# A change to a kernel

A Trainium2 kernel in Tile. Each change is traced through the code before it is run; then its result is given, and at the end why.

## The reference

~~~python
import numpy as np
import jax
import jax.numpy as jnp
def _softmax(x, axis=-1):
    return jax.nn.softmax(x, axis=axis)
def _gelu(x):
    return jax.nn.gelu(x, approximate=True)
def _silu(x):
    return jax.nn.silu(x)
def _sigmoid(x):
    return jax.nn.sigmoid(x)
def _layernorm(x, axis=-1, eps=1e-05):
    m = jnp.mean(x, axis=axis, keepdims=True)
    v = jnp.var(x, axis=axis, keepdims=True)
    return (x - m) / jnp.sqrt(v + eps)
def _scatter_add(tgt, idx, src, axis=0):
    return tgt.at[idx].add(src)
def _segment_sum(src, seg, n):
    return jax.ops.segment_sum(src, seg, n)
kernel_name = 'mk_prb_d1_jaxref_r4_628b53'
def setup_inputs(seed: int=0):
    np.random.seed(seed)
    _w = jnp.asarray
    def _L0_attn_setup():
        import jax, jax.numpy as jnp
        import numpy as np
        import math
        E = 512
        H = 16
        D = E // H
        def _alibi_slopes(n):
            def pow2_slopes(n):
                start = 2 ** (-2 ** (-(math.log2(n) - 3)))
                return [start * start ** i for i in range(n)]
            if math.log2(n).is_integer():
                return pow2_slopes(n)
            c = 2 ** math.floor(math.log2(n))
            return pow2_slopes(c) + _alibi_slopes(2 * c)[::2][:n - c]
        def _alibi_bias(seq_len):
            slopes = jnp.asarray(_alibi_slopes(H), dtype=jnp.float32)
            pos = jnp.arange(seq_len)
            rel = jnp.abs(pos[None, :] - pos[:, None]).astype(jnp.float32)
            return -slopes[:, None, None] * rel[None, :, :]
        key = jax.random.key(seed)
        ks = jax.random.split(key, 5)
        B, S = (2, 512)
        scale = 1.0 / math.sqrt(E)
        x = jax.random.normal(ks[0], (B, S, E), dtype=jnp.float32)
        Wq = jax.random.normal(ks[1], (E, E), dtype=jnp.float32) * scale
        Wk = jax.random.normal(ks[2], (E, E), dtype=jnp.float32) * scale
        Wv = jax.random.normal(ks[3], (E, E), dtype=jnp.float32) * scale
        Wo = jax.random.normal(ks[4], (E, E), dtype=jnp.float32) * scale
        z = jnp.zeros((E,), dtype=jnp.float32)
        return {'x': x, 'Wq': Wq, 'bq': z, 'Wk': Wk, 'bk': z, 'Wv': Wv, 'bv': z, 'Wo': Wo, 'bo': z}
    _L0_attn_in = _L0_attn_setup()
    def _L0_ffn_setup():
        import jax, jax.numpy as jnp
        import numpy as np
        TOP_K = 2
        key = jax.random.key(seed)
        k1, k2, k3, k4 = jax.random.split(key, 4)
        B, S, H, I, E = (2, 256, 512, 352, 8)
        hidden_states = jax.random.normal(k1, (B, S, H), dtype=jnp.float32)
        gate_w = jax.random.normal(k2, (E, H), dtype=jnp.float32) * (1.0 / np.sqrt(H))
        w1 = jax.random.normal(k3, (E, 2 * I, H), dtype=jnp.float32) * (1.0 / np.sqrt(H))
        w2 = jax.random.normal(k4, (E, H, I), dtype=jnp.float32) * (1.0 / np.sqrt(I))
        return {'hidden_states': hidden_states, 'gate_w': gate_w, 'w1': w1, 'w2': w2}
    _L0_ffn_in = _L0_ffn_setup()
    _d = {'L0_attn_x': _L0_attn_in['x'], 'L0_attn_Wq': _L0_attn_in['Wq'], 'L0_attn_bq': _L0_attn_in['bq'], 'L0_attn_Wk': _L0_attn_in['Wk'], 'L0_attn_bk': _L0_attn_in['bk'], 'L0_attn_Wv': _L0_attn_in['Wv'], 'L0_attn_bv': _L0_attn_in['bv'], 'L0_attn_Wo': _L0_attn_in['Wo'], 'L0_attn_bo': _L0_attn_in['bo'], 'L0_ffn_gate_w': _L0_ffn_in['gate_w'], 'L0_ffn_w1': _L0_ffn_in['w1'], 'L0_ffn_w2': _L0_ffn_in['w2']}
    _x0 = _d['L0_attn_x']
    _d['L0_attn_x'] = jax.random.normal(jax.random.fold_in(jax.random.key(seed), 1), (4, 1024, 512), dtype=_x0.dtype)
    del _x0
    return _d
def reference(L0_attn_x, L0_attn_Wq, L0_attn_bq, L0_attn_Wk, L0_attn_bk, L0_attn_Wv, L0_attn_bv, L0_attn_Wo, L0_attn_bo, L0_ffn_gate_w, L0_ffn_w1, L0_ffn_w2):
    def _L0_attn_ref(x, Wq, bq, Wk, bk, Wv, bv, Wo, bo):
        import jax, jax.numpy as jnp
        import numpy as np
        import math
        E = 512
        H = 16
        D = E // H
        def _alibi_slopes(n):
            def pow2_slopes(n):
                start = 2 ** (-2 ** (-(math.log2(n) - 3)))
                return [start * start ** i for i in range(n)]
            if math.log2(n).is_integer():
                return pow2_slopes(n)
            c = 2 ** math.floor(math.log2(n))
            return pow2_slopes(c) + _alibi_slopes(2 * c)[::2][:n - c]
        def _alibi_bias(seq_len):
            slopes = jnp.asarray(_alibi_slopes(H), dtype=jnp.float32)
            pos = jnp.arange(seq_len)
            rel = jnp.abs(pos[None, :] - pos[:, None]).astype(jnp.float32)
            return -slopes[:, None, None] * rel[None, :, :]
        B, S, _ = x.shape
        def proj(W, b):
            return (x @ W.T + b).reshape(B, S, H, D).transpose(0, 2, 1, 3)
        q = proj(Wq, bq)
        k = proj(Wk, bk)
        v = proj(Wv, bv)
        scores = jnp.einsum('bhqd,bhkd->bhqk', q, k) / math.sqrt(D)
        causal = jnp.triu(jnp.ones((S, S), dtype=bool), k=1)
        scores = jnp.where(causal[None, None], -jnp.inf, scores)
        scores = scores + _alibi_bias(S)[None]
        probs = jax.nn.softmax(scores, axis=-1)
        out = jnp.einsum('bhqk,bhkd->bhqd', probs, v)
        out = out.transpose(0, 2, 1, 3).reshape(B, S, E)
        return out @ Wo.T + bo
    def _L0_ffn_ref(hidden_states, gate_w, w1, w2):
        import jax, jax.numpy as jnp
        import numpy as np
        TOP_K = 2
        B, S, H = hidden_states.shape
        E = gate_w.shape[0]
        T = B * S
        x = hidden_states.reshape(T, H)
        logits = jnp.einsum('th,eh->te', x, gate_w)
        probs = jax.nn.softmax(logits, axis=-1)
        topw, sel = jax.lax.top_k(probs, TOP_K)
        topw = topw / jnp.sum(topw, axis=-1, keepdims=True)
        combine = jnp.zeros((T, E), dtype=x.dtype).at[jnp.arange(T)[:, None], sel].add(topw)
        gate_up = jnp.einsum('th,eoh->eto', x, w1)
        g, u = jnp.split(gate_up, 2, axis=-1)
        act = jax.nn.silu(g) * u
        expert_out = jnp.einsum('eti,ehi->eth', act, w2)
        out = jnp.einsum('eth,te->th', expert_out, combine)
        return out.reshape(B, S, H)
    x = L0_attn_x
    xn = _layernorm(x, axis=-1)
    x = x + _L0_attn_ref(xn, L0_attn_Wq, L0_attn_bq, L0_attn_Wk, L0_attn_bk, L0_attn_Wv, L0_attn_bv, L0_attn_Wo, L0_attn_bo) + _L0_ffn_ref(xn, L0_ffn_gate_w, L0_ffn_w1, L0_ffn_w2)
    return x
_drawn_inputs = setup_inputs
def setup_inputs(seed=0):
    import zlib
    import numpy as np
    out = dict(_drawn_inputs(seed))
    spreads = {'L0_attn_bq': (0.0, 0.389),
     'L0_attn_bk': (0.0, 0.8),
     'L0_attn_bv': (0.0, 0.1),
     'L0_attn_bo': (0.0, 0.1)}
    factors = {}
    for name, (base, spread) in spreads.items():
        noise = np.random.default_rng([zlib.crc32(name.encode()), seed]).standard_normal(out[name].shape)
        drawn = base * np.exp(spread * noise) if base else spread * noise
        out[name] = jnp.asarray(drawn.astype(out[name].dtype))
    for name, factor in factors.items():
        out[name] = (out[name] * factor).astype(out[name].dtype)
    return out
~~~

## The kernel

This version passes the check below. Lines that stand in the diff are not repeated here, as marked.

~~~python
import math
from contextlib import ExitStack
import concourse.bass as bass
import concourse.tile as tile
from concourse import mybir
# ... lines 6 to 11 stand in the diff
PSUM = bass.MemoryType.PSUM
P = 128
EPS = 1e-5
MASKED = 1e30
HUGE = 3e38
def alibi_slopes(n):
    start = 2 ** (-(2 ** (-(math.log2(n) - 3))))
    return [start * start**i for i in range(n)]
@with_exitstack
def kernel_body(
    ctx: ExitStack,
    tc: tile.TileContext,
    x: bass.AP,
    wqT: bass.AP,
    bq: bass.AP,
    wkT: bass.AP,
    bk: bass.AP,
    wvT: bass.AP,
    bv: bass.AP,
    woT: bass.AP,
    bo: bass.AP,
    gateT: bass.AP,
    w1T: bass.AP,
    w2T: bass.AP,
    out: bass.AP,
    B: int,
):
    nc = tc.nc
    T, E = x.shape
    S = T // B
    H = 16
    D = E // H
    HC = P // D
# ... lines 45 to 67 stand in the diff
    nc.scalar.dma_start(gate_sb, gateT.rearrange("(c p) n -> p c n", p=P))
    bq_sb = const.tile([P, NC], F32, tag="bq", name="bq_sb")
    bk_sb = const.tile([P, NC], F32, tag="bk", name="bk_sb")
    nc.scalar.dma_start(bq_sb, bq.rearrange("(c p) -> p c", p=P))
    nc.scalar.dma_start(bk_sb, bk.rearrange("(c p) -> p c", p=P))
    bv_sb = const.tile([P, E], F32, tag="bv", name="bv_sb")
    bo_sb = const.tile([P, E], F32, tag="bo", name="bo_sb")
    nc.scalar.dma_start(bv_sb, bv.partition_broadcast(P))
    nc.scalar.dma_start(bo_sb, bo.partition_broadcast(P))
    qscale = const.tile([P, NC], F32, tag="qscale", name="qscale")
    for h in range(H):
        p0 = (h % HC) * D
        nc.gpsimd.memset(
            qscale[p0 : p0 + D, h // HC : h // HC + 1], -1.0 / (math.sqrt(D) * slopes[h])
        )
    logits = const.tile([P, NT, NE], F32, tag="logits", name="logits")
    with tc.tile_pool(name="ln", bufs=3) as ln, tc.tile_pool(
# ... lines 85 to 119 stand in the diff
        for t in range(NT):
            nc.vector.max(top[:, t, :], logits[:, t, :])
            nc.vector.max_index(idx[:, t, :], top[:, t, :], logits[:, t, :])
        idf = ln.tile([P, NT, 2], F32, tag="idf", name="idf", bufs=1)
        nc.vector.tensor_copy(idf, idx[:, :, 0:2])
        iota = ln.tile([P, NE], F32, tag="iota", name="iota", bufs=1)
        nc.gpsimd.iota(
            iota, pattern=[[1, NE]], base=0, channel_multiplier=0, allow_small_or_imprecise_dtypes=True
        )
        ex = ln.tile([P, NT, 1], F32, tag="ex", name="ex", bufs=1)
        share = ln.tile([P, NT, 2], F32, tag="share", name="share", bufs=1)
        nc.vector.tensor_tensor(ex, top[:, :, 1:2], top[:, :, 0:1], ALU.subtract)
        nc.scalar.activation(ex, ex, AF.Exp)
        nc.vector.tensor_scalar(share[:, :, 0:1], ex, 1.0, None, ALU.add)
        nc.vector.reciprocal(share[:, :, 0:1], share[:, :, 0:1])
        nc.vector.tensor_tensor(share[:, :, 1:2], share[:, :, 0:1], ex, ALU.mult)
        pick = ln.tile([P, NT, NE], F32, tag="pick", name="pick", bufs=1)
        for j, dst in enumerate((comb, pick)):
            nc.vector.tensor_tensor(
                dst,
                iota.unsqueeze(1).to_broadcast([P, NT, NE]),
                idf[:, :, j : j + 1].to_broadcast([P, NT, NE]),
                ALU.is_equal,
            )
            nc.vector.tensor_tensor(
                dst, dst, share[:, :, j : j + 1].to_broadcast([P, NT, NE]), ALU.mult
            )
# ... lines 147 to 157 stand in the diff
            pattern=[[-1, S]],
            base=S - P,
            channel_multiplier=1,
            allow_small_or_imprecise_dtypes=True,
        )
        nc.gpsimd.affine_select(
            out=rel,
            in_=rel,
            compare_op=ALU.is_ge,
            fill=MASKED,
            base=S - P,
# ... lines 169 to 359 stand in the diff
                y = ps_y.tile([P, E], F32, tag="y", name=f"ye_{e}_{t}")
                for f, (_, m) in enumerate(FCH):
                    nc.tensor.matmul(
                        y,
                        lhsT=act[:m, f, n * P : (n + 1) * P],
                        rhs=w2[:m, f, :],
                        start=(f == 0),
# ... lines 367 to 376 stand in the diff
            w2 = we.tile([P, NF, E], F32, tag="w2", name=f"w2_{e}")
            nc.sync.dma_start(w1, w1T[e].rearrange("(c p) f -> p c f", p=P))
# ... lines 379 to 385 stand in the diff
                    pu = ps_u.tile([P, TB], F32, tag="u", name=f"pu_{e}_{tb}_{f}")
                    for ps, w0 in ((pg, f0), (pu, FI + f0)):
                        for c in range(NC):
# ... lines 389 to 395 stand in the diff
                    sg = mo.tile([P, TB], F32, tag="sg", name=f"sg_{e}_{tb}_{f}", bufs=3)
                    nc.scalar.activation(sg[:m, :], pg[:m, :], AF.Silu)
                    nc.vector.tensor_tensor(act[:m, f, :], sg[:m, :], pu[:m, :], ALU.mult)
                if pending is not None:
                    down(*pending)
                pending = (e, tb, act, w2)
        down(*pending)
def kernel(**inputs):
    import numpy as _np
    import concourse.bacc as _bacc
    import concourse.tile as _tile
    from concourse import mybir as _mybir
    from concourse.bass_utils import run_bass_kernel_spmd as _run
    x = _np.asarray(inputs["L0_attn_x"])
    B, S, E = x.shape
    def turned(name):
        a = _np.asarray(inputs[name])
        return _np.ascontiguousarray(_np.swapaxes(a, -1, -2))
    laid = {
        "x": _np.ascontiguousarray(x.reshape(B * S, E)),
        "wqT": turned("L0_attn_Wq"),
        "bq": _np.ascontiguousarray(inputs["L0_attn_bq"]),
        "wkT": turned("L0_attn_Wk"),
        "bk": _np.ascontiguousarray(inputs["L0_attn_bk"]),
        "wvT": turned("L0_attn_Wv"),
        "bv": _np.ascontiguousarray(inputs["L0_attn_bv"]),
        "woT": turned("L0_attn_Wo"),
        "bo": _np.ascontiguousarray(inputs["L0_attn_bo"]),
        "gateT": turned("L0_ffn_gate_w"),
        "w1T": turned("L0_ffn_w1"),
        "w2T": turned("L0_ffn_w2"),
    }
    nc = _bacc.Bacc("TRN2", target_bir_lowering=False, num_devices=1)
    arrays, args = {}, []
    for name, a in laid.items():
        arrays[f"in_{name}"] = a
        args.append(
            nc.dram_tensor(f"in_{name}", a.shape, _mybir.dt.from_np(a.dtype), kind="ExternalInput").ap()
        )
    args.append(nc.dram_tensor("out_0", (B * S, E), F32, kind="ExternalOutput").ap())
    with _tile.TileContext(nc) as tc:
        kernel_body(tc, *args, B=B)
    r = _run(nc, [arrays], core_ids=[0])
    return r.results[0]["out_0"].reshape(B, S, E)
~~~

## The check

Each version is built for the chip and then run in the instruction-level simulator with its race detector on. The run must end, and the outputs must be finite and agree with the reference within bounds. A version can fail by a data race, a semaphore race, a deadlock, NaN or inf, wrong values, a read of memory that it has not written, or a refusal by the build. The simulator fills memory that was never written with NaN and refuses most reads of bytes that still belong to an earlier tile. Tile gives a tile its slot at its first write; tiles of one tag take their slots in the order in which the code first writes them, while other ready work may be reordered; a deadlock over slots is found when the kernel is built.

## Change 1, to the kernel above

~~~diff
--- before.py
+++ after.py
@@ -6,6 +6,7 @@
 from concourse.masks import make_identity
 from concourse._compat import with_exitstack
 F32 = mybir.dt.float32
+BF16 = mybir.dt.bfloat16
 U32 = mybir.dt.uint32
 AF = mybir.ActivationFunctionType
 ALU = mybir.AluOpType
@@ -45,23 +46,27 @@
     NC = E // P
     NT = T // P
     ST = S // P
+    QB = 512
+    NQ = S // QB
+    QT = QB // P
     NE = gateT.shape[1]
     FI = w2T.shape[1]
     slopes = alibi_slopes(H)
     const = ctx.enter_context(tc.tile_pool(name="const", bufs=1))
-    acc = const.tile([P, NT, E], F32, tag="acc", name="acc")
-    xnT = const.tile([P, NC, T], F32, tag="xnT", name="xnT")
+    dram = ctx.enter_context(tc.tile_pool(name="dram", bufs=1, space=bass.MemoryType.DRAM))
+    xn_d = [
+        dram.tile([P, NC, LGT * P], F32, name=f"xn_d{g}")
+        for LGT in (4,)
+        for g in range(NT // LGT)
+    ]
+    acc_d = [dram.tile([P, E], F32, name=f"acc_d{t}") for t in range(NT)]
     comb = const.tile([P, NT, NE], F32, tag="comb", name="comb")
     ident = const.tile([P, P], F32, tag="ident", name="ident")
+    identb = const.tile([P, P], BF16, tag="identb", name="identb")
     LG = 4
     x_t = x.rearrange("(g n p) e -> g p n e", p=P, n=LG)
-    for g in range(NT // LG):
-        for n in range(LG) if g == 0 else [None]:
-            src, dst = x_t[g], acc[:, g * LG : (g + 1) * LG, :]
-            if n is not None:
-                src, dst = src[:, n, :], dst[:, n, :]
-            nc.sync.dma_start(dst, src)
     make_identity(nc, ident)
+    nc.vector.tensor_copy(identb, ident)
     eps = const.tile([P, 1], F32, tag="eps", name="eps")
     nc.gpsimd.memset(eps, EPS)
     gate_sb = const.tile([P, NC, NE], F32, tag="gate", name="gate_sb")
@@ -85,35 +90,42 @@
         name="ln_ps", bufs=3, space=PSUM
     ) as ln_ps, tc.tile_pool(name="lg_ps", bufs=2, space=PSUM) as lg_ps:
         for g in range(NT // LG):
+            xg = ln.tile([P, LG, E], F32, tag="xg", name=f"xg{g}")
+            for n in range(LG) if g == 0 else [None]:
+                s_, d_ = x_t[g], xg
+                if n is not None:
+                    s_, d_ = s_[:, n, :], d_[:, n, :]
+                nc.sync.dma_start(d_, s_)
             mv = ln.tile([P, LG, 2], F32, tag="mv", name=f"mv{g}")
             for n in range(LG):
                 t = g * LG + n
                 stats = ln.tile([P, 6], F32, tag="stats", name=f"stats{t}")
-                nc.vector.bn_stats(stats, acc[:, t, :])
+                nc.vector.bn_stats(stats, xg[:, n, :])
                 nc.vector.bn_aggr(mv[:, n, :], stats)
             rstd = ln.tile([P, LG, 1], F32, tag="rstd", name=f"rstd{g}")
             nc.scalar.activation(rstd, mv[:, :, 1:2], AF.Sqrt, bias=eps)
             nc.vector.reciprocal(rstd, rstd)
             plg = lg_ps.tile([P, LG, NE], F32, tag="plg", name=f"plg{g}")
+            xnT = ln.tile([P, NC, LG * P], F32, tag="xnT", name=f"xnT{g}")
             for n in range(LG):
                 t = g * LG + n
                 xn = ln.tile([P, E], F32, tag="xn", name=f"xn{t}")
                 nc.vector.tensor_scalar(
-                    xn, acc[:, t, :], mv[:, n, 0:1], rstd[:, n, :], ALU.subtract, ALU.mult
-                )
-                nc.gpsimd.tensor_tensor(acc[:, t, :], acc[:, t, :], bo_sb, ALU.add)
+                    xn, xg[:, n, :], mv[:, n, 0:1], rstd[:, n, :], ALU.subtract, ALU.mult
+                )
                 ptr = ln_ps.tile([P, NC, P], F32, tag="ptr", name=f"ptr{t}")
                 for c in range(NC):
                     nc.tensor.transpose(ptr[:, c, :], xn[:, c * P : (c + 1) * P], ident)
-                nc.scalar.copy(xnT[:, :, t * P : (t + 1) * P], ptr)
+                nc.scalar.copy(xnT[:, :, n * P : (n + 1) * P], ptr)
                 for c in range(NC):
                     nc.tensor.matmul(
                         plg[:, n, :],
-                        lhsT=xnT[:, c, t * P : (t + 1) * P],
+                        lhsT=xnT[:, c, n * P : (n + 1) * P],
                         rhs=gate_sb[:, c, :],
                         start=(c == 0),
                         stop=(c == NC - 1),
                     )
+            nc.gpsimd.dma_start(xn_d[g], xnT)
             nc.vector.tensor_copy(logits[:, g * LG : (g + 1) * LG, :], plg)
         top = ln.tile([P, NT, 8], F32, tag="top", name="top", bufs=1)
         idx = ln.tile([P, NT, 8], U32, tag="idx", name="idx", bufs=1)
@@ -147,11 +159,10 @@
         nc.vector.tensor_tensor(comb, comb, pick, ALU.add)
     with ExitStack() as actx:
         wp = actx.enter_context(tc.tile_pool(name="wp", bufs=1))
-        qkv = actx.enter_context(tc.tile_pool(name="qkv", bufs=2))
-        sp = actx.enter_context(tc.tile_pool(name="sp", bufs=3))
-        ps_s = actx.enter_context(tc.tile_pool(name="ps_s", bufs=2, space=PSUM))
-        ps_t = actx.enter_context(tc.tile_pool(name="ps_t", bufs=2, space=PSUM))
-        ps_m = actx.enter_context(tc.tile_pool(name="ps_m", bufs=2, space=PSUM))
+        qkv = actx.enter_context(tc.tile_pool(name="qkv", bufs=1))
+        sp = actx.enter_context(tc.tile_pool(name="sp", bufs=2))
+        ps_s = actx.enter_context(tc.tile_pool(name="ps_s", bufs=6, space=PSUM))
+        ps_o = actx.enter_context(tc.tile_pool(name="ps_o", bufs=1, space=PSUM))
         rel = wp.tile([P, S], F32, tag="rel", name="rel")
         nc.gpsimd.iota(
             rel,
@@ -169,191 +180,295 @@
             pattern=[[-1, S]],
             channel_multiplier=1,
         )
-        weights = {}
-        def load_weights(c):
+        NK = ST
+        place = wp.tile([P, NK], F32, tag="place", name="place")
+        nc.gpsimd.iota(
+            place,
+            pattern=[[P, NK]],
+            base=-(S - QB),
+            channel_multiplier=1,
+            allow_small_or_imprecise_dtypes=True,
+        )
+        kbias = wp.tile([P, H, NK], F32, tag="kbias", name="kbias")
+        for h in range(H):
+            nc.gpsimd.tensor_scalar(kbias[:, h, :], place, slopes[h], None, ALU.mult)
+        qplace = wp.tile([P, QT, HC], F32, tag="qplace", name="qplace")
+        nc.gpsimd.iota(
+            qplace,
+            pattern=[[P, QT], [0, HC]],
+            base=0,
+            channel_multiplier=1,
+            allow_small_or_imprecise_dtypes=True,
+        )
+        ones_b = wp.tile([P, P], BF16, tag="ones_b", name="ones_b")
+        nc.gpsimd.memset(ones_b, 1.0)
+        ones_f = wp.tile([P, D], F32, tag="ones_f", name="ones_f")
+        nc.gpsimd.memset(ones_f, 1.0)
+        terms = []
+        for k in range(2):
+            t3 = wp.tile([P, QT, HC, D], BF16, tag=f"terms{k}", name=f"terms{k}")
+            nc.gpsimd.memset(t3, 0.0)
+            terms.append(t3)
+        wv_sb = wp.tile([P, NC, E], F32, tag="wv", name="wv_sb")
+        wo_sb = wp.tile([P, NC, E], F32, tag="wo", name="wo_sb")
+        nc.sync.dma_start(wv_sb, wvT.rearrange("(i p) o -> p i o", p=P))
+        nc.sync.dma_start(wo_sb, woT.rearrange("(i p) o -> p i o", p=P))
+        units = [(b, c) for b in range(B) for c in range(NC)]
+        xnT, qs, ks, vs, oTs, mTs = {}, {}, {}, {}, {}, {}
+        def load_x(b):
+            for s in range(NQ):
+                t = qkv.tile([P, NC, QB], F32, tag="xnT", name=f"xnT_{b}_{s}", bufs=3)
+                nc.sync.dma_start(t, xn_d[b * NQ + s])
+                xnT[b, s] = t
+        def qk_pieces(b, c):
             cols = slice(c * P, (c + 1) * P)
-            ws = []
-            for name, w in (("wq", wqT), ("wk", wkT), ("wv", wvT)):
-                t = wp.tile([P, NC, P], F32, tag=name, name=f"{name}{c}")
+            if c == 0:
+                load_x(b)
+            ws = {}
+            for name, w in (("q", wqT), ("k", wkT)):
+                t = wp.tile([P, NC, P], F32, tag=f"w{name}", name=f"w{name}_{b}_{c}", bufs=2)
                 nc.sync.dma_start(t, w[:, cols].rearrange("(i p) o -> p i o", p=P))
-                ws.append(t)
-            wo = wp.tile([P, E], F32, tag="wo", name=f"wo{c}", bufs=2)
-            nc.sync.dma_start(wo, woT[cols, :])
-            weights[c] = (*ws, wo)
-        groups = [(c, b) for c in range(NC) for b in range(B)]
-        heads = {}
-        def project(c, b):
-            if b == 0:
-                load_weights(c)
-            wq, wk, wv, _ = weights[c]
-            qT = qkv.tile([P, S], F32, tag="qT", name=f"qT_{c}_{b}")
-            kT = qkv.tile([P, S], F32, tag="kT", name=f"kT_{c}_{b}")
-            v = qkv.tile([P, ST, HC, D + 1], F32, tag="v", name=f"v_{c}_{b}")
-            nc.gpsimd.memset(v[:, :, :, D : D + 1], 1.0)
-            heads[c, b] = (qT, kT, v)
-            def qk_piece(which, w, dst, s0, n):
-                ps = ps_m.tile([P, 512], F32, tag="m", name=f"p{which}_{c}_{b}_{s0}")
+                ws[name] = t
+            def piece(which, s):
+                ps = ps_s.tile([P, QB], F32, tag="s", name=f"p{which}_{b}_{c}_{s}")
                 for i in range(NC):
                     nc.tensor.matmul(
-                        ps[:, :n],
-                        lhsT=w[:, i, :],
-                        rhs=xnT[:, i, b * S + s0 : b * S + s0 + n],
+                        ps,
+                        lhsT=ws[which][:, i, :],
+                        rhs=xnT[b, s][:, i, :],
                         start=(i == 0),
                         stop=(i == NC - 1),
                     )
+                dst = qkv.tile([P, QB], F32, tag=which, name=f"{which}_{b}_{c}_{s}", bufs=5)
                 if which == "q":
                     nc.vector.tensor_scalar(
-                        dst[:, s0 : s0 + n],
-                        ps[:, :n],
-                        bq_sb[:, c : c + 1],
-                        qscale[:, c : c + 1],
-                        ALU.add,
-                        ALU.mult,
-                    )
+                        dst, ps, bq_sb[:, c : c + 1], qscale[:, c : c + 1], ALU.add, ALU.mult
+                    )
+                    qs[b, c, s] = dst
                 else:
-                    nc.scalar.activation(
-                        dst[:, s0 : s0 + n], ps[:, :n], AF.Identity, bias=bk_sb[:, c : c + 1]
-                    )
-            def v_piece(t0, n):
-                ps = ps_m.tile([P, 4, P], F32, tag="m", name=f"pv_{c}_{b}_{t0}")
-                for t in range(n):
-                    tok = b * S + (t0 + t) * P
-                    for i in range(NC):
-                        nc.tensor.matmul(
-                            ps[:, t, :],
-                            lhsT=xnT[:, i, tok : tok + P],
-                            rhs=wv[:, i, :],
-                            start=(i == 0),
-                            stop=(i == NC - 1),
-                        )
-                for t in range(n):
-                    nc.vector.tensor_tensor(
-                        v[:, t0 + t, :, 0:D],
-                        ps[:, t, :].rearrange("p (h d) -> p h d", d=D),
-                        bv_sb[:, c * P : (c + 1) * P].rearrange("p (h d) -> p h d", d=D),
-                        ALU.add,
-                    )
-            for s0 in range(0, S, 512):
-                n = min(512, S - s0)
-                yield lambda s0=s0, n=n: qk_piece("q", wq, qT, s0, n)
-                yield lambda s0=s0, n=n: qk_piece("k", wk, kT, s0, n)
-            for t0 in range(0, ST, 4):
-                yield lambda t0=t0: v_piece(t0, min(4, ST - t0))
-        n_evacuated = 0
-        def evacuate(dst, src):
-            nonlocal n_evacuated
-            n_evacuated += 1
-            if n_evacuated % 2:
-                nc.scalar.copy(dst, src)
-            else:
-                nc.vector.tensor_copy(dst, src)
-        probs, sums = {}, {}
-        def scores(u):
-            c, b, i, h = u
-            qT, kT, _ = heads[c, b]
+                    nc.scalar.activation(dst, ps, AF.Identity, bias=bk_sb[:, c : c + 1])
+                    ks[b, c, s] = dst
+            return [lambda w=w, s=s: piece(w, s) for s in range(NQ) for w in "qk"]
+        def v_pieces(b):
+            def piece(t):
+                ps = ps_s.tile([P, E], F32, tag="s", name=f"pv_{b}_{t}")
+                for i in range(NC):
+                    nc.tensor.matmul(
+                        ps,
+                        lhsT=xnT[b, t // QT][:, i, (t % QT) * P : (t % QT + 1) * P],
+                        rhs=wv_sb[:, i, :],
+                        start=(i == 0),
+                        stop=(i == NC - 1),
+                    )
+                v = qkv.tile([P, E], F32, tag="v", name=f"v_{b}_{t}", bufs=12)
+                nc.vector.tensor_tensor(v, ps, bv_sb, ALU.add)
+                vs[b, t] = v
+            return [lambda t=t: piece(t) for t in range(ST)]
+        def out_pieces(b):
+            def piece(i):
+                t = b * ST + i
+                xr = sp.tile([P, E], F32, tag="xr", name=f"xr{t}")
+                nc.sync.dma_start(xr, x[t * P : (t + 1) * P, :])
+                nc.gpsimd.tensor_tensor(xr, xr, bo_sb, ALU.add)
+                y = ps_s.tile([P, E], F32, tag="s", name=f"y{t}")
+                for c in range(NC):
+                    nc.tensor.matmul(
+                        y,
+                        lhsT=oTs[b, c, i // QT][:, (i % QT) * P : (i % QT + 1) * P],
+                        rhs=wo_sb[:, c, :],
+                        start=(c == 0),
+                        stop=(c == NC - 1),
+                    )
+                nc.vector.tensor_tensor(xr, y, xr, ALU.add)
+                nc.sync.dma_start(acc_d[t], xr)
+            return [lambda i=i: piece(i) for i in range(ST)]
+        M_GROUPS = [
+            (s, i, k0)
+            for s in range(NQ)
+            for i in range(s * QT, (s + 1) * QT)
+            for k0 in range(0, (i + 1) * P, QB)
+        ]
+        S_GROUPS = [(s, j) for s in range(NQ) for j in range((s + 1) * QT)]
+        leasts = {}
+        def largest(b, c, g):
+            s, i, k0 = M_GROUPS[g]
             L = (i + 1) * P
-            r = slice(h * D, (h + 1) * D)
-            ps = ps_s.tile([P, S], F32, tag="s", name=f"s_{c}_{b}_{i}_{h}")
-            for k0 in range(0, L, 512):
-                k1 = min(L, k0 + 512)
+            n = min(QB, L - k0)
+            pss = []
+            for h in range(HC):
+                r = slice(h * D, (h + 1) * D)
+                ps = ps_s.tile([P, QB], F32, tag="s", name=f"m_{b}_{c}_{g}_{h}")
                 nc.tensor.matmul(
-                    ps[:, k0:k1],
-                    lhsT=qT[r, i * P : (i + 1) * P],
-                    rhs=kT[r, k0:k1],
+                    ps[:, :n],
+                    lhsT=qs[b, c, s][r, (i % QT) * P : (i % QT + 1) * P],
+                    rhs=ks[b, c, k0 // QB][r, :n],
                     start=True,
                     stop=True,
                 )
-            slope = slopes[c * HC + h]
-            pr = sp.tile([P, S], F32, tag="pr", name=f"pr_{c}_{b}_{i}_{h}")
-            least = sp.tile([P, 1], F32, tag="least", name=f"least_{c}_{b}_{i}_{h}", bufs=4)
-            nc.vector.tensor_tensor_reduce(
-                out=pr[:, :L],
-                in0=ps[:, :L],
-                in1=rel[:, S - L :],
-                scale=slope,
-                scalar=HUGE,
-                op0=ALU.add,
-                op1=ALU.min,
-                accum_out=least,
-            )
-            nc.scalar.activation(pr[:, :L], pr[:, :L], AF.Exp, bias=least, scale=-1.0)
-            probs[u] = pr
-        def values(u):
-            c, b, i, h = u
-            v = heads[c, b][2]
-            pr = probs.pop(u)
-            if h == 0:
-                sums[c, b, i] = ps_m.tile([P, HC, D + 1], F32, tag="m", name=f"o_{c}_{b}_{i}")
-            o = sums[c, b, i]
-            for j0 in range(0, i + 1, 4):
-                n = min(4, i + 1 - j0)
-                pt = ps_t.tile([P, 4, P], F32, tag="t", name=f"pt_{c}_{b}_{i}_{h}_{j0}")
-                for j in range(n):
-                    nc.tensor.transpose(
-                        pt[:, j, :], pr[:, (j0 + j) * P : (j0 + j + 1) * P], ident
-                    )
-                prT = sp.tile([P, 4, P], F32, tag="prT", name=f"prT_{c}_{b}_{i}_{h}_{j0}", bufs=4)
-                evacuate(prT[:, :n, :], pt[:, :n, :])
-                for j in range(n):
+                pss.append(ps)
+            if k0 == 0 and i % QT == 0:
+                leasts[s] = sp.tile([P, NQ, QT, HC], F32, tag="least", name=f"l_{b}_{c}_{s}")
+            lt = leasts[s]
+            for h in range(HC):
+                junk = sp.tile([P, QB], BF16, tag="junk", name=f"junk_{b}_{c}_{g}_{h}")
+                nc.vector.tensor_tensor_reduce(
+                    out=junk[:, :n],
+                    in0=pss[h][:, :n],
+                    in1=rel[:, S - L + k0 : S - L + k0 + n],
+                    scale=1.0,
+                    scalar=HUGE if k0 == 0 else lt[:, k0 // QB - 1, i % QT, h : h + 1],
+                    op0=ALU.add,
+                    op1=ALU.min,
+                    accum_out=lt[:, k0 // QB, i % QT, h : h + 1],
+                )
+            if i % QT == QT - 1 and k0 + n == L:
+                finish_largest(b, c, s)
+        def finish_largest(b, c, s):
+            lt = leasts.pop(s)[:, s]
+            t3 = terms[s % 2]
+            f = sp.tile([P, QT, HC], F32, tag="f", name=f"f_{b}_{c}_{s}")
+            nc.vector.tensor_tensor(f, qplace, lt, ALU.subtract)
+            for k in range(3):
+                nc.vector.tensor_copy(t3[:, :, :, k], f)
+                if k < 2:
+                    nc.vector.tensor_tensor(f, f, t3[:, :, :, k], ALU.subtract)
+            pt = ps_s.tile([P, QT, P], BF16, tag="s", name=f"pt_{b}_{c}_{s}")
+            for i in range(QT):
+                nc.tensor.transpose(
+                    pt[:, i, :], t3[:, i].rearrange("p h d -> p (h d)"), identb
+                )
+            mT = sp.tile([P, QT, P], BF16, tag="mT", name=f"mT_{b}_{c}_{s}", bufs=3)
+            nc.vector.tensor_copy(mT, pt)
+            mTs[b, c, s] = mT.rearrange("p i q -> p (i q)")
+        probs = {}
+        def scores(b, c, g):
+            s, j = S_GROUPS[g]
+            q0 = max(j * P - s * QB, 0)
+            n = QB - q0
+            pss = []
+            for h in range(HC):
+                r = slice(h * D, (h + 1) * D)
+                ps = ps_s.tile([P, QB], F32, tag="s", name=f"s_{b}_{c}_{g}_{h}")
+                nc.tensor.matmul(
+                    ps[:, :n],
+                    lhsT=ks[b, c, j // QT][r, (j % QT) * P : (j % QT + 1) * P],
+                    rhs=qs[b, c, s][r, q0:],
+                    start=True,
+                    stop=False,
+                )
+                pss.append(ps)
+            for h in range(HC):
+                nc.tensor.matmul(
+                    pss[h][:, :n],
+                    lhsT=ones_b[h * D : h * D + 3, :],
+                    rhs=mTs[b, c, s][h * D : h * D + 3, q0:],
+                    start=False,
+                    stop=True,
+                )
+            prs = []
+            for h in range(HC):
+                hh = c * HC + h
+                pr = sp.tile([P, QB], F32, tag="pr", name=f"pr_{b}_{c}_{g}_{h}", bufs=10)
+                d = j + (NK - QT) - s * QT
+                nc.scalar.activation(
+                    pr[:, :n],
+                    pss[h][:, :n],
+                    AF.Exp,
+                    bias=kbias[:, hh, d : d + 1],
+                    scale=-slopes[hh],
+                )
+                if j * P >= s * QB:
+                    nc.gpsimd.affine_select(
+                        out=pr[:, :P],
+                        in_=pr[:, :P],
+                        compare_op=ALU.is_ge,
+                        fill=0.0,
+                        base=0,
+                        pattern=[[1, P]],
+                        channel_multiplier=-1,
+                    )
+                prs.append(pr)
+            probs[b, c, g] = prs
+        def values(b, c, g):
+            s, j = S_GROUPS[g]
+            q0 = max(j * P - s * QB, 0)
+            n = QB - q0
+            prs = probs.pop((b, c, g))
+            if j == 0:
+                oTs[b, c, s] = (
+                    ps_o.tile([P, QB], F32, tag="o", name=f"o_{b}_{c}_{s}"),
+                    ps_o.tile([P, QB], F32, tag="sum", name=f"sum_{b}_{c}_{s}"),
+                )
+            o, sm = oTs[b, c, s]
+            last = j == (s + 1) * QT - 1
+            for dst in (o, sm):
+                for h in range(HC):
+                    col = c * P + h * D
                     nc.tensor.matmul(
-                        o[:, h, :],
-                        lhsT=prT[:, j, :],
-                        rhs=v[:, j0 + j, h, :],
-                        start=(j0 + j == 0),
-                        stop=(j0 + j == i),
-                    )
-        def output(c, b, i):
-            o = sums.pop((c, b, i))
-            inv = sp.tile([P, HC, 1], F32, tag="inv", name=f"inv_{c}_{b}_{i}", bufs=2)
-            nc.vector.reciprocal(inv, o[:, :, D : D + 1])
-            on = sp.tile([P, P], F32, tag="on", name=f"on_{c}_{b}_{i}", bufs=2)
-            nc.vector.tensor_tensor(
-                on.rearrange("p (h d) -> p h d", d=D),
-                o[:, :, 0:D],
-                inv.to_broadcast([P, HC, D]),
-                ALU.mult,
-            )
-            pt = ps_m.tile([P, P], F32, tag="m", name=f"pot_{c}_{b}_{i}")
-            nc.tensor.transpose(pt, on, ident)
-            oT = sp.tile([P, P], F32, tag="oT", name=f"oT_{c}_{b}_{i}", bufs=2)
-            nc.scalar.copy(oT, pt)
-            y = ps_m.tile([P, E], F32, tag="m", name=f"y_{c}_{b}_{i}")
-            nc.tensor.matmul(y, lhsT=oT, rhs=weights[c][3], start=True, stop=True)
-            t = b * ST + i
-            nc.vector.tensor_tensor(acc[:, t, :], y, acc[:, t, :], ALU.add)
-        for piece in project(*groups[0]):
+                        dst[h * D : (h + 1) * D, q0:],
+                        lhsT=vs[b, j][:, col : col + D] if dst is o else ones_f,
+                        rhs=prs[h][:, :n],
+                        start=(j == 0),
+                        stop=last,
+                        skip_group_check=True,
+                    )
+            if last:
+                inv = sp.tile([P, QB], F32, tag="inv", name=f"inv_{b}_{c}_{s}")
+                nc.vector.reciprocal(inv, sm)
+                oT = sp.tile([P, QB], F32, tag="oT", name=f"oT_{b}_{c}_{s}", bufs=10)
+                nc.vector.tensor_tensor(oT, o, inv, ALU.mult)
+                oTs[b, c, s] = oT
+        for piece in qk_pieces(*units[0]) + v_pieces(0)[:QT]:
             piece()
-        waiting, ended = [], []
-        def advance(keep):
-            while len(waiting) > keep:
-                u = waiting.pop(0)
-                values(u)
-                if ended:
-                    output(*ended.pop(0))
-                if u[3] == HC - 1:
-                    ended.append(u[:3])
-        for n, (c, b) in enumerate(groups):
-            pieces = list(project(*groups[n + 1])) if n + 1 < len(groups) else []
-            for i in range(ST):
-                for h in range(HC):
-                    scores((c, b, i, h))
-                    waiting.append((c, b, i, h))
-                    advance(2)
-                    if h == 1 and pieces:
-                        pieces.pop(0)()
-            for piece in pieces:
-                piece()
-        advance(0)
-        for done in ended:
-            output(*done)
+        late_v = v_pieces(0)[QT:]
+        NG = len(S_GROUPS)
+        assert NG == len(M_GROUPS)
+        todo = qk_pieces(*units[1])
+        for g in range(NG):
+            largest(*units[0], g)
+            if g % 3 == 0 and todo:
+                todo.pop(0)()
+        for piece in todo:
+            piece()
+        behind = None
+        out_todo = []
+        for n, (b, c) in enumerate(units):
+            todo = late_v + out_todo
+            late_v, out_todo = [], []
+            if n + 2 < len(units):
+                todo += qk_pieces(*units[n + 2])
+            if c == NC - 1 and b + 1 < B:
+                vp = v_pieces(b + 1)
+                todo += vp[:QT]
+                late_v = vp[QT:]
+            for g in range(NG):
+                scores(b, c, g)
+                if behind is not None:
+                    values(*behind)
+                behind = (b, c, g)
+                if n + 1 < len(units):
+                    largest(*units[n + 1], g)
+                take = -(-len(todo) // (NG - g))
+                for _ in range(take):
+                    todo.pop(0)()
+            if c == NC - 1:
+                values(*behind)
+                behind = None
+                out_todo = out_pieces(b)
+        for piece in out_todo:
+            piece()
     FCH = [(f, min(P, FI - f)) for f in range(0, FI, P)]
     NF = len(FCH)
     TB = 512
-    with tc.tile_pool(name="we", bufs=2) as we, tc.tile_pool(name="mo", bufs=2) as mo, tc.tile_pool(
-        name="ps_g", bufs=2, space=PSUM
-    ) as ps_g, tc.tile_pool(name="ps_u", bufs=2, space=PSUM) as ps_u, tc.tile_pool(
-        name="ps_y", bufs=4, space=PSUM
-    ) as ps_y:
+    with tc.tile_pool(name="big", bufs=1) as big, tc.tile_pool(name="we", bufs=2) as we, tc.tile_pool(
+        name="mo", bufs=2
+    ) as mo, tc.tile_pool(name="ps_g", bufs=2, space=PSUM) as ps_g, tc.tile_pool(
+        name="ps_u", bufs=2, space=PSUM
+    ) as ps_u, tc.tile_pool(name="ps_y", bufs=4, space=PSUM) as ps_y:
+        accs = [big.tile([P, E], F32, tag=f"acc{t}", name=f"acc{t}") for t in range(NT)]
+        xts = [
+            big.tile([P, NC, TB], F32, tag=f"xt{tb}", name=f"xt{tb}") for tb in range(T // TB)
+        ]
         def down(e, tb, act, w2):
             for n in range(TB // P):
                 t = tb * (TB // P) + n
@@ -367,10 +482,10 @@
                         stop=(f == NF - 1),
                     )
                 nc.vector.scalar_tensor_tensor(
-                    acc[:, t, :], y, comb[:, t, e : e + 1], acc[:, t, :], ALU.mult, ALU.add
+                    accs[t], y, comb[:, t, e : e + 1], accs[t], ALU.mult, ALU.add
                 )
                 if e == NE - 1:
-                    nc.sync.dma_start(out[t * P : (t + 1) * P, :], acc[:, t, :])
+                    nc.sync.dma_start(out[t * P : (t + 1) * P, :], accs[t])
         pending = None
         for e in range(NE):
             w1 = we.tile([P, NC, 2 * FI], F32, tag="w1", name=f"w1_{e}")
@@ -379,7 +494,11 @@
             for f, (f0, m) in enumerate(FCH):
                 nc.sync.dma_start(w2[:m, f, :], w2T[e, f0 : f0 + m, :])
             for tb in range(T // TB):
-                toks = slice(tb * TB, (tb + 1) * TB)
+                if e == 0:
+                    nc.sync.dma_start(xts[tb], xn_d[tb])
+                    for n in range(TB // P):
+                        t = tb * (TB // P) + n
+                        nc.scalar.dma_start(accs[t], acc_d[t])
                 act = mo.tile([P, NF, TB], F32, tag="act", name=f"act_{e}_{tb}")
                 for f, (f0, m) in enumerate(FCH):
                     pg = ps_g.tile([P, TB], F32, tag="g", name=f"pg_{e}_{tb}_{f}")
@@ -389,7 +508,7 @@
                             nc.tensor.matmul(
                                 ps[:m, :],
                                 lhsT=w1[:, c, w0 : w0 + m],
-                                rhs=xnT[:, c, toks],
+                                rhs=xts[tb][:, c, :],
                                 start=(c == 0),
                                 stop=(c == NC - 1),
                             )
~~~

### Trace

1. Hunks in order.
 - The `BF16` name is added.
 - `acc` and `xnT` leave SBUF for the DRAM tiles `xn_d` (8) and `acc_d` (32). `identb` is added.
 - The layer norm loads `xg`, builds a per-group `xnT` and stores it to DRAM.
 - The attention pools change: `ps_s` takes 6 banks and `ps_o` 2 tags of 1.
 - `place`, `kbias`, `qplace`, `ones_b`, `ones_f` and `terms` are added.
 - Attention becomes pieces: `largest` finds the row minimum, `scores` builds transposed scores, `values` accumulates output and sums, `out_pieces` projects.
 - The FFN reloads `accs` and `xts`.

2. Shapes: B=4, S=1024, T=4096, NT=32, ST=NK=8, QB=512, NQ=2, QT=4. `xn_d[b * NQ + s]` runs over 0..7, and each tile covers 512 tokens. The layer norm writes columns `n * P : (n + 1) * P` for token tile g*4+n, so the token order matches. Each `acc_d[t]` is written by `out_pieces` for t=b*8+i before the FFN reads it. Names differ per DRAM tile, so the tags differ if an omitted tag follows the given name. The DRAM accesses are accesses to Tile tiles, so Tile orders them.

3. Space. The FFN is the largest phase: `accs` 64 KiB, `xts` 64 KiB, `w1` 22 KiB, `w2` 12 KiB, `act` 12 KiB and `sg` 6 KiB make 180 KiB, plus about 8 KiB of constants. The Trainium skill gives about 208 KiB usable, so it fits. PSUM is 6+2=8 banks in attention.

4. Does the schedule deadlock over `q`/`k` with `bufs=5`? Each unit makes two of each, and three units overlap.
 - S_GROUPS has 4+8=12 entries, and M_GROUPS also has 4+8=12.
 - At n=0, todo is 4 late v pieces and then 4 qk pieces. The second k piece is taken at g=7, after `scores` at g=7 last reads k of slice 0.
 - At n=1, todo is only the 4 qk pieces, and the second k piece comes at g=3. Its slot is freed by reads at g=4..7, later in the code. Its evacuation must be passed by those scores.
 - Those scores do not need that new k tile. The piece holds one `s` bank, leaving five, and a score group or a `largest` group takes four. `pr` has 10 slots against 8 live.
 - Ready work may be reordered, so this is a delay and no cycle.

5. Other slots.
 - `v` has 12: 8 of batch b plus 4 of b+1 at n=3. The late four come at n=4, after `values(*behind)` closed batch 0.
 - `xnT` has 3: batch 1 is loaded at n=2, after the last qk piece of batch 0 at n=1.
 - `oT` has 10: 8 of a batch, plus one in the next unit and one traced in the unit after. `out_pieces` ends at g=7 of n=4.
 These hold.

6. Are the late values present in time? At n=4, todo is 4+8+4=16. Two pieces go at each of g=0..3, so v tiles 4..7 exist by g=1. `values` needs j=4 of slice 1 at g=8. Present.

7. Minimum. `rel[:, S - L + k0 : ...]` equals S-P+p-(S-L+k) = q-k. For s=1, k0=0 writes `lt[:, 0]`, then k0=512 seeds from it and writes `lt[:, 1]`. `finish_largest` takes `[:, s]`, so slice 0 reads index 0 and slice 1 reads index 1, both fully written. The result is m = min(ps + q - k), with ps = -score/slope.

8. Three bf16 terms hold f = q_local - m to about 24 bits. The transpose puts term k of head h at partition h*32+k. `ones_b[h * D : h * D + 3, :]` has the same start partition and 3 rows. The second matmul adds f to the bank of that head only. Concurrent row tiles write different banks, as the Trainium skill on PSUM requires. The transpose input and its PSUM output are both bf16.

9. Bias: d=j+4-4s, so `place` gives jP+p-s*512. Slice 0 uses d=4..7, slice 1 uses d=0..7. The exponent is then -slope*(ps + q - k - m), that is score - slope*(q-k) - max, which is right for allowed pairs.

10. `values`: head h writes partitions 32h..32h+31 of `o` and `sum`. Starts at j=0 cover all 512 columns since q0=0. The Trainium skill says `first_mm` clears a bank times the quadrants written, so the four heads do not clear each other. Diagonal tiles later add to columns q0 on. Sound.

11. Is the exponential finite before the mask? The earlier kernel put MASKED into the argument before Exp. Now `nc.scalar.activation(pr[:, :n], ..., AF.Exp, ...)` runs over the whole diagonal tile, and only afterwards `nc.gpsimd.affine_select(... fill=0.0 ...)` clears k>q. The maximum came from `rel` with the masked part excluded, so future keys are unbounded by it.
 - `alibi_slopes(16)` starts at 2^-0.5 = 0.7071. For q local 0 and k local 127 the exponent is score_k - max_q + 0.7071*127 = score_k - max_q + 89.80.
 - fp32 overflows above ln(3.4e38) = 88.72. Overflow needs score_k - max_q > -1.08.
 - With layer-normed inputs and weights of scale 1/sqrt(512), scores have spread about 1, and max_q is near the query's own best score, often about 0 to 1. The condition is met in a large part of 32 diagonal tiles (4 batches, 8 tiles). Distance 126 (89.09) offers two more pairs per tile.
 So inf is written into `pr` for head 0 with near certainty.

12. Does that inf reach the output? `affine_select` fills rather than multiplies, so `pr` is 0 there before `values` reads it. The sums stay positive and the output would be finite. The overflow itself appears in an instruction's result. Whether the simulator stops on it is not printed; the Trainium skill does not say.

13. FFN: `xts[tb]` and `accs[t]` are loaded at e=0 before the first `down` for that tb. Shapes and comb indices are unchanged.

14. Weighing: slots, indices and PSUM use close. The seed given as a tile slice in `tensor_tensor_reduce` and the bf16 `junk` are small build doubts. The certain anomaly is the unmasked Exp of step 11, an infinity on the way though later replaced. The forecast is failure there, with a pass if intermediate infinities are tolerated.

Verdict before the run: it produces NaN or inf (chance of passing: 40 in 100).

### Result

The version produced NaN or inf.

~~~text
NonfiniteError: dt.float32@s_0_0_0_0_1171_set:[[512, 128], [1, 512]]_acted has 10 nonfinite elements, 0.0152587890625%
~~~

## Trying a fix

Step 11 found it: `s_0_0_0_0` is batch 0, chunk 0, group 0, head 0, the first diagonal tile; 10 of its 128 x 512 Exp results (0.0152587890625%) are nonfinite. The exponent needs bounding before `AF.Exp`; `max` against `place` does so while leaving allowed pairs intact.

~~~diff
--- before.py
+++ after.py
@@ -371,4 +371,8 @@
                 pr = sp.tile([P, QB], F32, tag="pr", name=f"pr_{b}_{c}_{g}_{h}", bufs=10)
                 d = j + (NK - QT) - s * QT
+                if j * P >= s * QB:
+                    nc.vector.tensor_scalar(
+                        pss[h][:, :P], pss[h][:, :P], place[:, d : d + 1], None, ALU.max
+                    )
                 nc.scalar.activation(
                     pr[:, :n],
~~~

With the bank value at least `place`, the exponent is at most zero up to rounding; allowed pairs already satisfy this, and later columns hold allowed keys only. `affine_select` still zeroes future keys. The clamp reads one PSUM tensor, writes fp32 back and allocates nothing. Banks are held through one more instruction, ordered by Tile. Remaining risks are slot ordering under the new Vector work and a later numerical fault hidden so far; passing is likely. Chance of passing: 85 in 100.

The patched version passed the check.

The pass, in a run not on a chip, confirms that bounding the exponent in the diagonal block removes the infinities and that no second fault lay behind them. The patch cures the fault: clamped entries reach at most about 1 and `affine_select` then zeroes the future keys. It gives up only that diagonal Exps now wait for a Vector instruction per head. The other tiles hold no future keys, so no other Exp needs mending.

## Why change 1 failed

The deciding rule comes from the message: the checker rejects an activation result that is not finite, whatever overwrites it afterwards. Before the change, `rel` with its `MASKED` entries was added to the scores ahead of Exp, so a future key's exponential was 0. On a chip (not run) the code's fill replaces the infinite entries before `values` reads them, so likely only the checker objects.

The trace in hindsight. The forecast was right, and step 11 decided it: 89.80 against 88.72 recounts. Its three pairs at distances 127 and 126 are fewer than the ten reported, so some lie at 125 or less; the step did not claim to list them all. Its "often about 0 to 1" for the row maximum was a guess. Step 12 left open whether the simulator stops on the intermediate infinity; the result settles that it does. Reaching this activation settles step 14's build doubts about the slice seed and the bf16 `junk`. Step 2 rested on a condition about omitted DRAM tags; the patched version, which keeps those tiles, passed, as did the schedule and slots of steps 4 to 6.

To carry over. When a causal mask moves from before the exponential to after it, compute the largest exponent among masked pairs, here steepest slope times tile distance plus score difference, against fp32's limit of about 88.7. A later fill does not hide the infinity from a checker that tests the result of the activation itself.
